# A change to a kernel

A Trainium2 kernel in raw Bass. Each change is traced through the code before it is run; then its result is given, and at the end why.

## The inputs

The reference program's inputs, by name, type and shape:

~~~text
x: float32 [4, 512, 512]
ctx_2048: float32 [4, 512, 512]
mask_Bx1xS2_ff0: float32 [4, 1, 512]
L0_attn_W_in: float32 [512, 1536]
L0_attn_b_in: float32 [1536]
L0_attn_W_out: float32 [512, 512]
L0_attn_b_out: float32 [512]
L0_attn_gamma: float32 [512]
L0_attn_beta: float32 [512]
L0_ffn_W_q: float32 [512, 128]
L0_ffn_keys: float32 [2, 64, 64]
L0_ffn_down_embed: float32 [1024, 512]
L0_ffn_up_embed: float32 [1024, 512]
L0_ffn_gate_w: float32 [512, 2048]
L0_ffn_up_w: float32 [512, 2048]
L0_ffn_down_w: float32 [2048, 512]
~~~

## The kernel

This version passes the check below. Parts that the changes do not touch are left out, as marked.

~~~python
from contextlib import ExitStack
import numpy as np
import concourse.bass as bass
from concourse import mybir
F32 = mybir.dt.float32
F32R = mybir.dt.float32r
BF16 = mybir.dt.bfloat16
I32 = mybir.dt.int32
U32 = mybir.dt.uint32
ALU = mybir.AluOpType
ACT = mybir.ActivationFunctionType
AX = mybir.AxisListType
P = 128
B, S, D = 4, 512, 512
KC = D // P
NT = B * S // P
TB = S // P
# ... lines 18 to 20 left out
GC = GF // P
NG = F // GF
NE, NK, TOPK, DQ = 1024, 64, 8, 64
LN_EPS = 1e-5
# ... lines 25 to 29 left out
UNITS = NG * TB
# ... lines 31 to 53 left out
        self.eng, self.sem, self.base, self.n = eng, sem, 0, 0
    def did(self, instruction):
        instruction.then_inc(self.sem, 1)
        self.n += 1
        return self.n
    def wait(self, n=None):
        self.eng.wait_ge(self.sem, self.base + (self.n if n is None else n))
def decoder_layer(nc, x, ctx, mask, w_in, b_in, w_out, b_out, gamma, beta, w_q, keys, down_embed, up_embed,
# ... lines 62 to 65 left out
    out_tiles = out.rearrange("b s d -> (b s) d").rearrange("(b k p h) d -> b k p (h d)", b=B, k=2, p=P)
# ... lines 67 to 73 left out
    with ExitStack() as whole:
        def sem(name):
            return whole.enter_context(nc.semaphore(name))
        def keep(name, shape, dt):
            return whole.enter_context(nc.sbuf_tensor(name, shape, dt))
        gu = [whole.enter_context(nc.psum_tensor(f"gu{i}", [P, 512], F32)) for i in range(4)]
        ob = [whole.enter_context(nc.psum_tensor(f"ob{i}", [P, 512], F32)) for i in range(4)]
        xall = keep("xall", [P, NT * D], F32)
# ... lines 82 to 84 left out
        neg_half = keep("neg_half", [P, 8], F32)
# ... lines 86 to 90 left out
        mv2 = keep("mv2", [P, TB, 2], F32)
        var2 = keep("var2", [P, TB], F32)
        rstd2 = keep("rstd2", [P, TB], F32)
        amax_x = keep("amax_x", [P, NT], F32)
        amax_c = keep("amax_c", [P, B], F32)
# ... lines 96 to 103 left out
        gate_s = [[w[:, 2 * s, D:3 * D].rearrange("p (c n) -> p c n", c=KC) for w in (w_hi, w_lo)] for s in range(2)]
        up_s = [[w[:, 2 * s + 1, D:3 * D].rearrange("p (c n) -> p c n", c=KC) for w in (w_hi, w_lo)] for s in range(2)]
        down_s = [[w[:, 2 * s:2 * s + GC, 0:D] for w in (w_hi, w_lo)] for s in range(2)]
        w_stage = [xhat[:, 2 * i:2 * i + 2].rearrange("p t n -> p (t n)") for i in range(2)]
        w_in_s = [sem("w_in0"), sem("w_in1")]
        whi_done, wlo_done, xm_in = sem("whi_done"), sem("wlo_done"), [sem(f"xm_in{b}") for b in range(B)]
# ... lines 110 to 120 left out
        with ExitStack() as first:
            def sb(name, shape, dt):
                return first.enter_context(nc.sbuf_tensor(name, shape, dt))
            wo_hi = sb("wo_hi", [P, KC, D], F32R)
            wo_lo = sb("wo_lo", [P, KC, D], F32R)
            stage = [sb(f"stage{i}", [P, KC * D], F32) for i in range(2)]
            xn_hi = sb("xn_hi", [P, KC, S], F32R)
            xn_lo = sb("xn_lo", [P, KC, S], F32R)
            xs = sb("xs", [P, 2, S], F32)
            qT = sb("qT", [P, KC, S], F32)
            y_hi = sb("y_hi", [P, KC, S], F32R)
            y_lo = sb("y_lo", [P, KC, S], F32R)
# ... lines 133 to 145 left out
            wgt = sb("wgt", [P, 2, 1], F32)
            ones_col = sb("ones_col", [P, 1], F32)
# ... lines 148 to 153 stand in the diff
            wq_raw, wo_raw = sem("wq_raw"), sem("wo_raw")
            gb_in, bq_in, bkv_in, hb_in = sem("gb_in"), sem("bq_in"), sem("bkv_in"), sem("hb_in")
            c_in, trig_in = sem("c_in"), sem("trig_in")
            w_hi_done, w_lo_done, wq_hi_done, wq_lo_done, wo_hi_done, wo_lo_done = (
                sem(n) for n in ("w_hi_done", "w_lo_done", "wq_hi_done", "wq_lo_done", "wo_hi_done", "wo_lo_done"))
            half_done = sem("half_done")
            var_ready, rstd_ready = sem("var_ready"), sem("rstd_ready")
            xhat_done, xt_mm, xs_done, hi_done, lo_done = sem("xhat_done"), sem("xt_mm"), sem("xs_done"), sem("hi_done"), sem("lo_done")
            kv_mm, kv_out, sq_done, wgt_ready, prod_done, asum_mm = (sem(n) for n in ("kv_mm", "kv_out", "sq_done", "wgt_ready", "prod_done", "asum_mm"))
            total_in, rsum_done, mix_mm, amul_done = sem("total_in"), sem("rsum_done"), sem("mix_mm"), sem("amul_done")
            qt_mm, qt_out, yhi_done, ylo_done = sem("qt_mm"), sem("qt_out"), sem("yhi_done"), sem("ylo_done")
# ... lines 165 to 171 stand in the diff
            CTX_ORDER = (B - 1, 0, 1, 2)
            def tile(j):
# ... lines 174 to 184 stand in the diff
                    sp.dma_start(xall[:, b * TB * D:(b + 1) * TB * D].rearrange("p (k n) -> p k n", k=2), x_tiles[b]).then_inc(x_in[b], 16)
                def load_ctx(b):
                    sp.dma_start(stage[1][:].rearrange("p (c n) -> p c n", c=KC), ctx_v[:, b]).then_inc(c_in, 16)
                sp.dma_start(xall[:, 0:2 * D], x_tiles[0][:, 0]).then_inc(x_half, 16)
                sp.dma_start(xall[:, 2 * D:4 * D], x_tiles[0][:, 1]).then_inc(x_in[0], 16)
                sp.dma_start(ident[:], consts[:, C_ID:C_ID + P]).then_inc(ident_in, 16)
                for c in range(KC):
                    sp.dma_start(w_stage_of(c), w_in_v[c][:, D:3 * D]).then_inc(w_raw[c], 16)
                sp.dma_start(b_kv[:], b_in[D:3 * D].partition_broadcast(P)).then_inc(bkv_in, 16)
# ... lines 194 to 217 left out
            def _(pool):
# ... lines 219 to 226 left out
                def add_bias(b):
                    pool.wait_ge(xhat_done, TB * (b + 1))
                    if b == 0:
                        pool.wait_ge(half_done, 1)
                    nc.gpsimd.dma_start(xall[:, b * TB * D:(b + 1) * TB * D].rearrange("p (t n) -> p t n", t=TB), half_bo[:].unsqueeze(1).broadcast_to([P, TB, D]),
                                        accum_op=ALU.add).then_inc(xb_in, 16)
# ... lines 233 to 245 left out
                def z_rstd(b):
                    pool.wait_ge(var2_ready, b + 1)
                    if b:
                        pool.wait_ge(x1_done, TB * b)
                    nc.gpsimd.tensor_tensor(rstd2[:], var2[:], neg_half[:, 0:TB], ALU.pow).then_inc(rstd2_ready, 1)
                x_rstd(0)
                for b in range(B):
                    if b >= 2:
                        z_rstd(b - 2)
                    weight(b, 0)
# ... lines 256 to 276 stand in the diff
                    act.dma_start(dst[:], src.rearrange("(c p) -> p c", p=P), allow_slow_non_contiguous=True).then_inc(count, 16)
                act.wait_ge(s_pool_const, 1)
                nc.scalar.activation(warm[:], neg_half[:, 0:1], ACT.Copy)
                def high_w(c):
                    act.wait_ge(w_raw[c], 16)
                    nc.scalar.activation(w_hi[:, c, D:3 * D], w_stage_of(c), ACT.Copy).then_inc(w_hi_done, 1)
# ... lines 283 to 288 left out
                def scaled_x(b, c):
                    j = KC * b + c
                    act.wait_ge(xt_mm, j + 1)
                    if j >= 2:
                        act.wait_ge(lo_done, j - 1)
                    nc.scalar.activation(xs[:, c % 2], ob[c % 2][:], ACT.Identity, scale=gam[:, c:c + 1], bias=bet[:, c:c + 1]).then_inc(xs_done, 1)
                def high_x(b, c):
                    act.wait_ge(xs_done, KC * b + c + 1)
                    if b and c == 0:
                        act.wait_ge(qt_mm, KC * b)
                    nc.scalar.activation(xn_hi[:, c], xs[:, c % 2], ACT.Copy).then_inc(hi_done, 1)
                def high(b, c):
                    scaled_x(b, c)
                    high_x(b, c)
                def squares(b, i):
# ... lines 304 to 316 left out
                def query(b, c):
                    act.wait_ge(qt_mm, KC * b + c + 1)
                    if b:
                        act.wait_ge(ylo_done, KC * (b - 1) + c + 1)
                    elif c == 0:
                        act.wait_ge(wq_lo_done, 1)
                        act.wait_ge(bq_in, 16)
                    nc.scalar.activation(qT[:, c], ob[2 + c % 2][:], ACT.Identity, bias=b_q[:, c:c + 1]).then_inc(qt_out, 1)
                def high_y(b, c):
# ... lines 326 to 336 stand in the diff
                        act.wait_ge(c_amax, B)
                        act.wait_ge(scale_done, 1)
# ... lines 339 to 341 left out
                    nc.scalar.activation(stage[1][:], stage[1][:], ACT.Copy, scale=scale_c[:, 0:1]).then_inc(c_scaled, 1)
                    act.wait_ge(c_scaled, n + 1)
                    nc.scalar.activation(stage[0][:].bitcast(BF16)[:, 0:KC * D], stage[1][:], ACT.Abs, scale=ROUND_TO_4_BITS).then_inc(c_y, 1)
# ... lines 345 to 354 left out
                for b in range(B):
# ... lines 356 to 363 left out
                    squares(b, 2)
                    if b:
# ... lines 366 to 396 stand in the diff
                def x_stats(b, tiles):
                    for i in tiles:
                        own.did(nc.vector.bn_stats(stat6[:, i], tile(b * TB + i)))
                def x_variance(b):
                    own.wait()
                    for i in range(TB):
                        own.did(nc.vector.bn_aggr(mv[:, b * TB + i], stat6[:, i]))
                    own.wait()
# ... lines 405 to 426 left out
                def low(b, c):
                    dve.wait_ge(hi_done, KC * b + c + 1)
                    nc.vector.tensor_tensor(xn_lo[:, c], xs[:, c % 2], xn_hi[:, c].bitcast(F32), ALU.subtract).then_inc(lo_done, 1)
                def ctx_amax(b):
                    dve.wait_ge(c_in, 16 * (b + 1))
                    nc.vector.tensor_reduce(amax_c[:, b:b + 1], stage[1][:], AX.X, ALU.max, apply_absolute_value=True).then_inc(c_amax, 1)
                def ctx_quantise(n):
                    b = CTX_ORDER[n]
                    dve.wait_ge(c_y, n + 1)
                    own.did(nc.vector.scalar_tensor_tensor(stage[1][:], stage[0][:].bitcast(BF16)[:, 0:KC * D], ROUND_SUBNORMAL, stage[1][:], ALU.max, ALU.add))
                    own.wait()
                    nc.vector.scalar_tensor_tensor(ctx_q[:, b * KC * D:(b + 1) * KC * D], stage[0][:].bitcast(BF16)[:, 0:KC * D], ROUND_SUBNORMAL, stage[1][:], ALU.max, ALU.subtract).then_inc(c_quant, 1)
                def largest(amax):
                    nc.vector.tensor_reduce(amax1[:, 0:1], amax, AX.X, ALU.max).then_inc(amax_t, 1)
# ... lines 441 to 460 left out
                def products(b, i):
# ... lines 462 to 472 left out
                    own.did(nc.vector.scalar_tensor_tensor(sinp.rearrange("p (n t) -> p n t", t=2), k_t[:, 0:ROT].rearrange("p (n t) -> p n t", t=2), w_t,
                                                           v_t[:, 0:ROT].rearrange("p (n t) -> p n t", t=2)[:, :, ::-1], ALU.mult, ALU.mult))
                    own.wait()
                    cos2 = trig[:, i, 0].unsqueeze(2).broadcast_to([P, P, 2])
                    sin2 = trig[:, i, 1].unsqueeze(2).broadcast_to([P, P, 2])
                    own.did(nc.vector.tensor_tensor(cosp.rearrange("p (n t) -> p n t", t=2), both[:, 0:ROT].rearrange("p (n t) -> p n t", t=2), cos2, ALU.mult))
                    nc.vector.tensor_tensor(sinp.rearrange("p (n t) -> p n t", t=2), sinp.rearrange("p (n t) -> p n t", t=2), sin2, ALU.mult).then_inc(prod_done, 1)
                def multiplier(b):
# ... lines 481 to 491 stand in the diff
                    dve.wait_ge(xb_in, 16 * (b + 1))
                    nc.vector.scalar_tensor_tensor(tile(j), tile(j), 2.0, att_bank(b, i)[:], ALU.mult, ALU.add).then_inc(z_done, 1)
                    dve.wait_ge(z_done, j + 1)
                    own.did(nc.vector.bn_stats(stat6[:, i], tile(j)))
                def variance(tiles):
                    own.wait()
                    for i in tiles:
                        own.did(nc.vector.bn_aggr(mv2[:, i], stat6[:, i]))
# ... lines 500 to 514 stand in the diff
                x_stats(0, (2, 3))
                x_variance(0)
                normalise(0)
                for c in range(KC):
                    low_w(c)
                    low(0, c)
                dve.wait_ge(bkv_in, 16)
                dve.wait_ge(trig_in, 16)
                for b in range(B):
                    if b >= 2:
                        ctx_quantise(2 * b - 4)
                    add_kv_bias(b, 0)
                    if b == 0:
                        add_kv_bias(b, 1)
                        low_wq()
# ... lines 530 to 547 stand in the diff
                        multiplier(b - 1)
                        for c in range(KC):
# ... lines 550 to 561 stand in the diff
                    products(b, 2)
                    if b == 0:
# ... lines 564 to 614 stand in the diff
                scale_all(scale_x, 1)
                first_steps.append(own.base + own.n)
            @block.tensor
            def _(pe):
                def three(dst, lhs_hi, lhs_lo, rhs_hi, rhs_lo, start, stop):
                    nc.tensor.matmul(dst, lhs_hi, rhs_hi, start=start, stop=False)
                    nc.tensor.matmul(dst, lhs_hi, rhs_lo, start=False, stop=False)
                    return nc.tensor.matmul(dst, lhs_lo, rhs_hi, start=False, stop=stop)
# ... lines 623 to 628 left out
                def transposes(b, c):
# ... lines 630 to 633 left out
                    for i in range(TB):
                        if c == 0:
                            pe.wait_ge(xhat_done, TB * b + i + 1)
                        last = nc.tensor.transpose(ob[c % 2][:, i * P:(i + 1) * P], xhat[:, i, c * P:(c + 1) * P], ident[:])
                    last.then_inc(xt_mm, 1)
                def key_value(b, i, k):
# ... lines 640 to 646 left out
                    cols = slice(i * P, (i + 1) * P)
                    for part, w in ((0, w_hi), (1, w_lo)):
                        for n in range(2):
                            nc.tensor.matmul(gu[2 * (i % 2) + n][:], xn_hi[:, k, cols], w[:, k, (1 + n) * D:(2 + n) * D], start=(k == 0 and part == 0), stop=False)
                    for n in range(2):
                        last = nc.tensor.matmul(gu[2 * (i % 2) + n][:], xn_lo[:, k, cols], w_hi[:, k, (1 + n) * D:(2 + n) * D], start=False, stop=(k == KC - 1))
# ... lines 653 to 664 stand in the diff
                    nc.tensor.matmul(ob[1][:, 0:2], mix[:, 2], rsum[:, 6:8], start=False, stop=False, skip_group_check=True)
                    nc.tensor.matmul(ob[1][:, 2:4], ident[:], rsum[:, 2:4], start=False, stop=True, skip_group_check=True).then_inc(mix_mm, 1)
# ... lines 667 to 672 stand in the diff
                        pe.wait_ge(qt_out, KC * (b - 1) + 3 + c)
                    if b == 0 and c == 0:
                        pe.wait_ge(wq_lo_done, 1)
                    for k in range(KC):
# ... lines 677 to 696 stand in the diff
                transposes(0, 1)
                transposes(0, 2)
# ... lines 699 to 705 left out
                for b in range(B):
                    if b:
# ... lines 708 to 710 left out
                        token_sums(b - 1)
                    for k in range(KC):
                        key_value(b, 2, k)
                    if b:
# ... lines 715 to 720 stand in the diff
                        gather_largest(0)
                    query(b, 1)
                    if b == 1:
                        spread(0)
# ... lines 725 to 749 stand in the diff
                    for c in range(KC):
                        last = nc.tensor.transpose(gu[i][:, c * P:(c + 1) * P], xall[:, i * D + c * P:i * D + (c + 1) * P], ident[:])
                    last.then_inc(x1t_mm, 1)
                for i in range(TB):
                    attention(LAST, i)
                pe.wait_ge(z_done, NT - 3)
                gather_largest(1)
                spread(1)
        with ExitStack() as second:
            def sb(name, shape, dt):
                return second.enter_context(nc.sbuf_tensor(name, shape, dt))
# ... lines 761 to 778 left out
            denom = sb("denom", [P, NT], F32)
# ... lines 780 to 782 left out
            stat6b = sb("stat6b", [P, 2, TB, 6], F32)
# ... lines 784 to 789 stand in the diff
            ctx_f32 = ctx_q[:].bitcast(F32)
            qT = ctx_f32[:, 0:NT * P]
            routing = ctx_f32[:, NT * P:2 * NT * P].rearrange("p (b k s h n) -> p b k s h n", b=B, k=2, s=2, h=2)
# ... lines 793 to 801 left out
            key_in, x2_out, row_in, x2_in = sem("key_in"), [sem(f"x2_out{b}") for b in range(B)], sem("row_in"), [sem("x2_in0"), sem("x2_in1")]
            y_scaled, y_done, q_done, cross_mm, z2_done, v3_ready, r3_ready, x2_done, x2t_mm, h2_done, l2_done = (
                sem(n) for n in ("y_scaled", "y_done", "q_done", "cross_mm", "z2_done", "v3_ready", "r3_ready", "x2_done", "x2t_mm", "h2_done", "l2_done"))
            gate_mm, up_mm, silu_done, mid_done, hhi_done, hlo_done, down_mm, acc_done = (
                sem(n) for n in ("gate_mm", "up_mm", "silu_done", "mid_done", "hhi_done", "hlo_done", "down_mm", "acc_done"))
            query_mm, query_out, route_mm, route_out, soft_in, exp_done = (sem(n) for n in ("query_mm", "query_out", "route_mm", "route_out", "soft_in", "exp_done"))
# ... lines 808 to 813 stand in the diff
            def x1t_bank(b, i):
# ... lines 815 to 817 left out
            PICKS = [(t, k) for t in range(NT) for k in range(TOPK + 1)]
# ... lines 819 to 829 left out
            def _(sp):
# ... lines 831 to 872 left out
                waiting += [(unit_of_dot((TOPK + 1) * (t - 1) - 1), 1, t, 0) for t in range(2, NT)]
                for _, tokens, a, r in sorted(waiting):
                    if tokens:
# ... lines 876 to 887 stand in the diff
                return ap if r == 2 else ap.rearrange("p c n -> p (c n)")
            def stage_of(r, slot):
                if r == 2:
                    return w_stage[slot].rearrange("p (c n) -> p c n", c=GC)
                return w_stage[slot][:, 0:KC * P] if r == 3 else w_stage[slot]
            @block.gpsimd
            def _(pool):
                own = Steps(pool, s_psteps)
                own.base, own.n = 0, TB * B
                def low_w(m, g_set, r, slot):
                    pool.wait_ge(whi_done, m + 1)
                    hi, lo = parts(g_set, r)
                    nc.gpsimd.tensor_tensor(flat(lo, r), stage_of(r, slot), flat(hi, r).bitcast(F32), ALU.subtract).then_inc(wlo_done, 1)
                def low_h(n, c):
                    pool.wait_ge(hhi_done, GC * n + c + 1)
                    hi, lo = h_of(n)
# ... lines 904 to 943 left out
                def final_power(b):
                    pool.wait_ge(var_out, b + 1)
                    nc.gpsimd.tensor_tensor(rstd3[:, b % 2], var3[:, b % 2], neg_half[:, 0:TB], ALU.pow).then_inc(rstd_out, 1)
# ... lines 947 to 950 left out
                for n in range(BODY, UNITS):
# ... lines 952 to 957 left out
                        low_w(m, (n // TB + 1) % 2, n % TB - 1, m % 2)
# ... lines 959 to 965 stand in the diff
                    act.wait_ge(w_in_s[slot], 16 * ((m - slot) // 2 + 1))
# ... lines 967 to 969 left out
                    elif r == 2:
# ... lines 971 to 973 left out
                    hi = parts(g_set, r)[0]
# ... lines 975 to 1050 left out
                for n in range(BODY, UNITS):
# ... lines 1052 to 1057 left out
                    if n % TB and n // TB + 1 < NG:
                        g, r = n // TB + 1, n % TB - 1
# ... lines 1060 to 1065 stand in the diff
                own.base, own.n = 0, first_steps[0]
                def quantise(b, tiles):
                    for i in tiles:
# ... lines 1069 to 1076 left out
                def residual(b, tiles):
                    for i in tiles:
                        j = TB * b + i
                        dve.wait_ge(cross_mm, j + 1)
                        dve.wait_ge(xm_in[b], 16)
                        nc.vector.scalar_tensor_tensor(tile(j), ob[i][:], unscale[:], tile(j), ALU.mult, ALU.add).then_inc(z2_done, 1)
                        dve.wait_ge(z2_done, j + 1)
                        own.did(nc.vector.bn_stats(stat6[:, i], tile(j)))
                def variance(ready):
                    own.wait()
                    for i in range(TB):
                        own.did(nc.vector.bn_aggr(mv2[:, i], stat6[:, i]))
                    own.wait()
                    nc.vector.tensor_scalar(var2[:], mv2[:, :, 1], LN_EPS, None, ALU.add).then_inc(ready, 1)
# ... lines 1091 to 1244 left out
                def add_down(unit, i):
                    dve.wait_ge(down_mm, TB * unit + i + 1)
                    j = TB * (unit % TB) + i
                    nc.vector.tensor_tensor(tile(j), ob[i][:], tile(j), ALU.add).then_inc(acc_done, 1)
                def final_stats(b, i):
                    dve.wait_ge(acc_done, TB * (UNITS - TB + b) + i + 1)
                    own.did(nc.vector.bn_stats(stat6b[:, b % 2, i], tile(TB * b + i)))
                def final_variance(b):
                    own.wait()
                    for i in range(TB):
                        own.did(nc.vector.bn_aggr(mv3[:, b % 2, i], stat6b[:, b % 2, i]))
                    own.wait()
                    if b >= 2:
                        dve.wait_ge(rstd_out, b - 1)
                    nc.vector.tensor_scalar(var3[:, b % 2], mv3[:, b % 2, :, 1], LN_EPS, None, ALU.add).then_inc(var_out, 1)
                def final_normalise(b):
                    dve.wait_ge(rstd_out, b + 1)
                    for i in range(TB):
                        nc.vector.tensor_scalar(tile(TB * b + i), tile(TB * b + i), mv3[:, b % 2, i, 0:1], rstd3[:, b % 2, i:i + 1], ALU.subtract, ALU.mult).then_inc(y_out, 1)
                for n in range(BODY, UNITS):
# ... lines 1265 to 1273 left out
                    for i in range(TB):
                        add_down(n - 1, i)
                        if n > UNITS - TB:
                            final_stats(n - (UNITS - TB) - 1, i)
                    if n > UNITS - TB:
# ... lines 1279 to 1292 stand in the diff
                    nc.tensor.matmul(dst, lhs[0], rhs[0], start=start, stop=False)
                    nc.tensor.matmul(dst, lhs[0], rhs[1], start=False, stop=False)
                    return nc.tensor.matmul(dst, lhs[1], rhs[0], start=False, stop=stop)
                def transposes(b, tiles, bank, count, free, ready=None):
                    for i in tiles:
# ... lines 1298 to 1300 left out
                        for c in range(KC):
                            j = TB * b + i
                            last = nc.tensor.transpose(gu[bank(i)][:, c * P:(c + 1) * P], xall[:, j * D + c * P:j * D + (c + 1) * P], ident[:])
                        last.then_inc(count, 1)
                def cross(b, free):
                    for i in range(TB):
                        free(i)
                        pe.wait_ge(q_done, TB * b + i + 1)
                        for c in range(KC):
                            last = nc.tensor.matmul(ob[i][:], x_q[:, i, c], ctx_q[:, (b * KC + c) * D:(b * KC + c + 1) * D], start=(c == 0), stop=(c == KC - 1))
                        last.then_inc(cross_mm, 1)
                def gate_up(n, g_set, tb, c, w_loads, between=None):
                    cols = slice(tb * S, (tb + 1) * S)
# ... lines 1314 to 1316 left out
                    for k in range(KC):
                        last = three(gu[2 * c][:], [w[:, k, fs] for w in gate_s[g_set]], (x2_hi[:, k, cols], x2_lo[:, k, cols]), k == 0, k == KC - 1)
# ... lines 1319 to 1323 left out
                    for k in range(KC):
                        last = three(gu[2 * c + 1][:], [w[:, k, fs] for w in up_s[g_set]], (x2_hi[:, k, cols], x2_lo[:, k, cols]), k == 0, k == KC - 1)
# ... lines 1326 to 1429 left out
~~~

## The check

Each version is built for the chip and then run in the instruction-level simulator with its race detector on. The run must end, and the outputs must be finite and agree with the reference within bounds. A version can fail by a data race, a semaphore race, a deadlock, NaN or inf, wrong values, a read of memory that it has not written, or a refusal by the build. The simulator fills memory that was never written with NaN and refuses most reads of bytes that still belong to an earlier tile. The race detector takes semaphore waits and drains, with what follows from them, as order. Queue order serves between TensorE's matmuls and transposes, except in the row-tile case below; on another engine it does not order a compute instruction's write after an earlier compute instruction's read, whatever the distance. It also counts as data races, when nothing orders them, two engines on one PSUM bank and 32-partition quadrant, reads included; two matmuls from different row tiles of one tiling mode into one bank and quadrant; and two Pool instructions in which different Q7 cores both read or both write the same 16 partitions, the cores being counted from each operand's start partition. A wait on an engine's compute instruction covers its earlier compute instructions. Most reads of SBUF or PSUM bytes last written under another tensor's name are refused, padding included.

## Change 1, to the kernel above

~~~diff
--- before.py
+++ after.py
@@ -148,6 +148,7 @@
             rsum = sb("rsum", [P, 8], F32)
             amul = sb("amul", [P, KC], F32)
             warm = sb("warm", [P, 1], F32)
+            minus_m2 = sb("minus_m2", [P, TB], F32)
             x_in = [sem(f"x_in{b}") for b in range(B)]
             x_half = sem("x_half")
             w_raw = [sem(f"w_raw{c}") for c in range(KC)]
@@ -165,7 +166,7 @@
             att_mm, xb_in, z_done, var2_ready, rstd2_ready = (sem(n) for n in ("att_mm", "xb_in", "z_done", "var2_ready", "rstd2_ready"))
             c_amax, c_scaled, c_y, c_quant = (sem(n) for n in ("c_amax", "c_scaled", "c_y", "c_quant"))
             amax_t, amax_b = sem("amax_t"), sem("amax_b")
-            x1_done = sem("x1_done")
+            x1_done, x1_centred, x1_scaled, minus_ready, x1_shifted = (sem(n) for n in ("x1_done", "x1_centred", "x1_scaled", "minus_ready", "x1_shifted"))
             arow_done, scale_done = sem("arow_done"), sem("scale_done")
             block = first.enter_context(nc.Block())
             LAST = B - 1
@@ -174,11 +175,10 @@
                 return xall[:, j * D:(j + 1) * D]
             def w_stage_of(c):
                 return stage[c // 2][:, (c % 2) * 2 * D:(c % 2 + 1) * 2 * D]
+            LAST_MAXIMA = (0, 1, 3, 2)
             def att_bank(b, i):
-                return ob[(2 + i) % TB] if b == LAST else ob[2 + i % 2]
+                return ob[(2 + i) % TB] if b >= LAST - 1 else ob[2 + i % 2]
             scale_bank = (ob[1], ob[2])
-            def y_of(b):
-                return (xn_hi, xn_lo) if b == LAST else (y_hi, y_lo)
             @block.sync
             def _(sp):
                 def load_x(b):
@@ -256,21 +256,29 @@
                     if b < LAST:
                         x_rstd(b + 1)
                     weight(b, 1)
+                    if b:
+                        add_bias(b - 1)
                     weight(b, 2)
                     add_products(b, 1)
                     add_products(b, 2)
                     weight(b, 3)
                     add_products(b, 3)
-                    add_bias(b)
-                for s, part in enumerate((gate_s[0], up_s[0])):
-                    pool.wait_ge(whi_done, s + 1)
-                    nc.gpsimd.tensor_tensor(part[1], w_stage[s].rearrange("p (c n) -> p c n", c=KC), part[0].bitcast(F32), ALU.subtract).then_inc(wlo_done, 1)
+                add_bias(LAST)
+                def minus_mean2(cols):
+                    nc.gpsimd.tensor_scalar(minus_m2[:, cols], mv2[:, cols, 0], -1.0, None, ALU.mult).then_inc(minus_ready, 1)
+                def last_z_rstd(cols):
+                    nc.gpsimd.tensor_tensor(rstd2[:, cols], var2[:, cols], neg_half[:, cols], ALU.pow).then_inc(rstd2_ready, 1)
+                pool.wait_ge(x1_done, TB * (LAST - 1))
+                pool.wait_ge(var2_ready, LAST)
+                minus_mean2(slice(0, TB))
+                last_z_rstd(slice(0, TB))
                 add_mask(0)
-                z_rstd(2)
                 for i in range(TB):
+                    pool.wait_ge(x1_scaled, i + 1)
                     pool.wait_ge(var2_ready, LAST + i + 1)
-                    pool.wait_ge(x1_done, TB * (LAST - 1) + i + 1)
-                    nc.gpsimd.tensor_tensor(rstd2[:, i:i + 1], var2[:, i:i + 1], neg_half[:, 0:1], ALU.pow).then_inc(rstd2_ready, 1)
+                    if i < TB - 1:
+                        minus_mean2(slice(i, i + 1))
+                    last_z_rstd(slice(i, i + 1))
             @block.scalar
             def _(act):
                 for dst, src, count in ((gam, gamma, gb_in), (bet, beta, gb_in), (b_q, b_in[0:D], bq_in)):
@@ -326,11 +334,9 @@
                     act.wait_ge(qt_out, KC * b + c + 1)
                     if c == 0:
                         act.wait_ge(amul_done, b + 1)
-                        if b == LAST:
-                            act.wait_ge(qt_mm, KC * B)
-                        elif b:
+                        if b:
                             act.wait_ge(att_mm, TB * b)
-                    nc.scalar.activation(y_of(b)[0][:, c], qT[:, c], ACT.Copy, scale=amul[:, c:c + 1]).then_inc(yhi_done, 1)
+                    nc.scalar.activation(y_hi[:, c], qT[:, c], ACT.Copy, scale=amul[:, c:c + 1]).then_inc(yhi_done, 1)
                 def ctx_scale(n):
                     act.wait_ge(c_in, 16 * (B + n))
                     if n == 0:
@@ -366,31 +372,56 @@
                         for c in range(KC):
                             high_y(b - 1, c)
                     if b == LAST:
-                        squares(b, 3)
+                        break
                     query(b, 0)
                     query(b, 1)
-                    if b < LAST:
-                        squares(b, 3)
-                    if b == LAST:
-                        act.wait_ge(kv_mm, NT)
-                        for s, part in enumerate((gate_s[0], up_s[0])):
-                            act.wait_ge(w_in_s[s], 16)
-                            nc.scalar.activation(part[0], w_stage[s].rearrange("p (c n) -> p c n", c=KC), ACT.Copy).then_inc(whi_done, 1)
+                    squares(b, 3)
                     query(b, 2)
-                    if b < LAST:
-                        scaled_x(b + 1, 0)
-                        scaled_x(b + 1, 1)
+                    scaled_x(b + 1, 0)
+                    scaled_x(b + 1, 1)
                     query(b, 3)
-                    if b < LAST:
-                        high_x(b + 1, 0)
-                        high_x(b + 1, 1)
-                        high(b + 1, 2)
-                        high(b + 1, 3)
+                    high_x(b + 1, 0)
+                    high_x(b + 1, 1)
+                    high(b + 1, 2)
+                    high(b + 1, 3)
                     if b in (1, 2):
                         ctx_scale(2 * b - 2)
+                def centre_x1(b, i):
+                    j = TB * b + i
+                    act.wait_ge(minus_ready, 1 + (i + 1 if b == LAST else 0))
+                    nc.scalar.activation(tile(j), tile(j), ACT.Identity, bias=minus_m2[:, i:i + 1]).then_inc(x1_centred, 1)
+                def scale_x1(b, i):
+                    j = TB * b + i
+                    act.wait_ge(rstd2_ready, LAST + (i + 1 if b == LAST else 0))
+                    if b == LAST:
+                        act.wait_ge(x1_done, TB * b + LAST_MAXIMA.index(i) + 1)
+                    else:
+                        act.wait_ge(x1_centred, i + 1)
+                    nc.scalar.activation(tile(j), tile(j), ACT.Copy, scale=rstd2[:, i:i + 1]).then_inc(x1_scaled, 1)
+                squares(LAST, 3)
+                act.wait_ge(kv_mm, NT)
+                for s, part in enumerate((gate_s[0], up_s[0])):
+                    act.wait_ge(w_in_s[s], 16)
+                    nc.scalar.activation(part[0], w_stage[s].rearrange("p (c n) -> p c n", c=KC), ACT.Copy).then_inc(whi_done, 1)
+                query(LAST, 0)
+                query(LAST, 1)
+                for i in range(2):
+                    centre_x1(LAST - 1, i)
+                    scale_x1(LAST - 1, i)
                 copy_sums(LAST)
+                query(LAST, 2)
+                for i in range(2, TB):
+                    centre_x1(LAST - 1, i)
+                    scale_x1(LAST - 1, i)
+                query(LAST, 3)
                 for c in range(KC):
                     high_y(LAST, c)
+                for i in range(TB - 1):
+                    centre_x1(LAST, i)
+                    if i:
+                        scale_x1(LAST, i - 1)
+                for i in LAST_MAXIMA[2:]:
+                    scale_x1(LAST, i)
             @block.vector
             def _(dve):
                 own = Steps(dve, s_steps)
@@ -481,11 +512,10 @@
                     dve.wait_ge(mix_mm, b + 1)
                     nc.vector.tensor_scalar(amul[:], ob[1][:, 0:KC], 0.5, 0.5, ALU.mult, ALU.add).then_inc(amul_done, 1)
                 def low_y(b, c):
-                    hi, lo = y_of(b)
                     dve.wait_ge(yhi_done, KC * b + c + 1)
                     if c == 0:
                         dve.wait_ge(amul_done, b + 1)
-                    nc.vector.scalar_tensor_tensor(lo[:, c], qT[:, c], amul[:, c:c + 1], hi[:, c].bitcast(F32), ALU.mult, ALU.subtract).then_inc(ylo_done, 1)
+                    nc.vector.scalar_tensor_tensor(y_lo[:, c], qT[:, c], amul[:, c:c + 1], y_hi[:, c].bitcast(F32), ALU.mult, ALU.subtract).then_inc(ylo_done, 1)
                 def residual(b, i):
                     j = TB * b + i
                     dve.wait_ge(att_mm, j + 1)
@@ -500,15 +530,28 @@
                     own.wait()
                     a, e = tiles[0], tiles[-1] + 1
                     nc.vector.tensor_scalar(var2[:, a:e], mv2[:, a:e, 1], LN_EPS, None, ALU.add).then_inc(var2_ready, 1)
+                def largest_x1(j):
+                    nc.vector.tensor_reduce(amax_x[:, j:j + 1], tile(j), AX.X, ALU.max, apply_absolute_value=True).then_inc(x1_done, 1)
                 def finish_x1(b, i):
                     j = TB * b + i
-                    if b == LAST:
-                        dve.wait_ge(rstd2_ready, LAST + i + 1)
-                    else:
-                        dve.wait_ge(rstd2_ready, b + 1)
+                    dve.wait_ge(rstd2_ready, b + 1)
                     own.did(nc.vector.tensor_scalar(tile(j), tile(j), mv2[:, i, 0:1], rstd2[:, i:i + 1], ALU.subtract, ALU.mult))
                     own.wait()
-                    nc.vector.tensor_reduce(amax_x[:, j:j + 1], tile(j), AX.X, ALU.max, apply_absolute_value=True).then_inc(x1_done, 1)
+                    largest_x1(j)
+                def largest_late(i):
+                    dve.wait_ge(x1_scaled, i + 1)
+                    largest_x1(TB * (LAST - 1) + i)
+                def largest_centred(i):
+                    dve.wait_ge(x1_centred, TB + i + 1)
+                    largest_x1(TB * LAST + i)
+                def shift_last():
+                    j = TB * LAST + TB - 1
+                    nc.vector.tensor_scalar(tile(j), tile(j), mv2[:, TB - 1, 0:1], None, ALU.subtract).then_inc(x1_shifted, 1)
+                    dve.wait_ge(x1_shifted, 1)
+                    largest_x1(j)
+                def low_ffn(s, part):
+                    dve.wait_ge(whi_done, s + 1)
+                    nc.vector.tensor_tensor(part[1], w_stage[s].rearrange("p (c n) -> p c n", c=KC), part[0].bitcast(F32), ALU.subtract).then_inc(wlo_done, 1)
                 dve.wait_ge(x_half, 16)
                 x_stats(0, (0, 1))
                 dve.wait_ge(x_in[0], 16)
@@ -530,18 +573,23 @@
                         products(b, 0)
                     if b < LAST:
                         next_stats(b + 1)
+                    else:
+                        for i in range(TB):
+                            finish_x1(1, i)
                     if b == 0:
                         dve.wait_ge(hb_in, 16)
                         nc.vector.tensor_scalar(half_bo[:], half_bo[:], 0.5, None, ALU.mult).then_inc(half_done, 1)
-                    if b == 1:
-                        ctx_amax(1)
                     if b:
                         add_kv_bias(b, 1)
                         products(b, 0)
+                    if b == 1:
+                        ctx_amax(2)
                     if b < LAST:
                         normalise(b + 1)
                     if b == 1:
-                        ctx_amax(2)
+                        ctx_amax(3)
+                        dve.wait_ge(c_amax, B)
+                        largest(amax_c[:])
                     add_kv_bias(b, 2)
                     products(b, 1)
                     if b:
@@ -550,12 +598,8 @@
                             low_y(b - 1, c)
                     else:
                         low_wo()
-                    if b == 1:
-                        ctx_amax(3)
-                        dve.wait_ge(c_amax, B)
-                        largest(amax_c[:])
-                    if b >= 2:
-                        ctx_quantise(2 * b - 3)
+                    if b == 2:
+                        ctx_quantise(1)
                     add_kv_bias(b, 3)
                     if b == 1:
                         scale_row(0)
@@ -564,51 +608,59 @@
                         ctx_amax(0)
                     if b == 1:
                         scale_all(scale_c, 0)
+                    if b == 2:
+                        for i in range(TB):
+                            finish_x1(0, i)
                     if b == LAST:
+                        break
+                    if b:
                         products(b, 3)
-                    if b >= 2:
-                        for i in range(TB):
-                            finish_x1(b - 2, i)
-                    if 0 < b < LAST:
-                        products(b, 3)
-                    if b < LAST:
-                        low(b + 1, 0)
-                        low(b + 1, 1)
+                    low(b + 1, 0)
+                    low(b + 1, 1)
                     if b:
                         residual(b - 1, 0)
-                    if b < LAST:
-                        low(b + 1, 2)
-                        low(b + 1, 3)
+                    low(b + 1, 2)
+                    low(b + 1, 3)
                     if b == 0:
                         products(b, 3)
-                    if b:
-                        residual(b - 1, 1)
-                        if b == LAST:
-                            multiplier(LAST)
-                            low_y(LAST, 0)
-                            low_y(LAST, 1)
-                        residual(b - 1, 2)
-                        if b == LAST:
-                            low_y(LAST, 2)
-                            low_y(LAST, 3)
-                        residual(b - 1, 3)
+                        ctx_amax(1)
+                    if b:
+                        for i in range(1, TB):
+                            residual(b - 1, i)
                         variance(range(TB))
-                finish_x1(2, 0)
-                finish_x1(2, 1)
+                residual(LAST - 1, 0)
+                products(LAST, 3)
+                for i in range(1, TB):
+                    residual(LAST - 1, i)
+                variance(range(TB))
+                ctx_quantise(3)
+                for s, part in enumerate((gate_s[0], up_s[0])):
+                    low_ffn(s, part)
+                multiplier(LAST)
+                largest_late(0)
+                largest_late(1)
+                largest_late(2)
+                for c in range(KC):
+                    low_y(LAST, c)
+                largest_late(3)
                 residual(LAST, 0)
+                dve.wait_ge(rstd2_ready, LAST)
                 variance((0,))
-                finish_x1(2, 2)
-                finish_x1(2, 3)
                 residual(LAST, 1)
                 variance((1,))
-                finish_x1(LAST, 0)
+                largest_centred(0)
                 residual(LAST, 2)
                 variance((2,))
-                finish_x1(LAST, 1)
+                largest_centred(1)
                 residual(LAST, 3)
                 variance((3,))
-                finish_x1(LAST, 2)
-                finish_x1(LAST, 3)
+                shift_last()
+                largest_centred(2)
+                dve.wait_ge(rstd2_ready, LAST + TB)
+                own.wait()
+                dve.wait_ge(x1_done, NT)
+                own.did(nc.vector.tensor_tensor(amax_x[:, TB * LAST:NT], amax_x[:, TB * LAST:NT], rstd2[:], ALU.mult))
+                own.wait()
                 dve.wait_ge(x1_done, NT)
                 largest(amax_x[:])
                 scale_row(1)
@@ -653,12 +705,16 @@
                     if k == KC - 1:
                         last.then_inc(kv_mm, 1)
                 def token_sums(b):
+                    if b == LAST:
+                        pe.wait_ge(z_done, TB * (b - 1) + 3)
                     pe.wait_ge(total_in, 16 * 3 * (b + 1))
                     pe.wait_ge(prod_done, TB * b + 1)
                     for c in range(8):
                         last = nc.tensor.matmul(ob[0][:, c:c + 1], total[:, c * P:(c + 1) * P], ones_col[:], start=(c == 0), stop=(c == 7), skip_group_check=True)
                     last.then_inc(asum_mm, 1)
                 def mix_sums(b):
+                    if b == LAST:
+                        pe.wait_ge(z_done, TB * (b - 1) + 4)
                     pe.wait_ge(rsum_done, b + 1)
                     nc.tensor.matmul(ob[1][:, 0:2], mix[:, 0], rsum[:, 0:2], start=True, stop=False, skip_group_check=True)
                     nc.tensor.matmul(ob[1][:, 0:2], mix[:, 1], rsum[:, 4:6], start=False, stop=False, skip_group_check=True)
@@ -667,6 +723,8 @@
                 def query(b, c):
                     if c >= 2:
                         pe.wait_ge(qt_out, KC * b + c - 1)
+                    elif b == LAST:
+                        pe.wait_ge(z_done, TB * (b - 1) + 1 + c)
                     elif b >= 2:
                         pe.wait_ge(z_done, TB * (b - 2) + 3 + c)
                     elif b:
@@ -677,20 +735,21 @@
                         last = three(ob[2 + c % 2][:], w_hi[:, k, c * P:(c + 1) * P], w_lo[:, k, c * P:(c + 1) * P], xn_hi[:, k], xn_lo[:, k], k == 0, k == KC - 1)
                     last.then_inc(qt_mm, 1)
                 def attention(b, i):
-                    hi, lo = y_of(b)
-                    if b == LAST:
-                        if i < 2:
-                            pe.wait_ge(z_done, TB * (b - 1) + 3 + i)
-                        elif i == 3:
-                            pe.wait_ge(amul_done, B)
+                    if b < LAST - 1:
+                        if i >= 2:
+                            pe.wait_ge(z_done, TB * b + i - 1)
+                        else:
+                            pe.wait_ge(qt_out, KC * (b + 1) + 3 + i)
                     elif i >= 2:
-                        pe.wait_ge(z_done, TB * b + i - 1)
+                        pe.wait_ge(*((rsum_done, b + 1), (amul_done, b + 1))[i - 2])
+                    elif b == LAST:
+                        pe.wait_ge(qt_out, KC * b + 3 + i)
                     else:
-                        pe.wait_ge(qt_out, KC * (b + 1) + 3 + i)
+                        pe.wait_ge(z_done, TB * (b - 1) + 3 + i)
                     for k in range(KC):
                         if i == 0:
                             pe.wait_ge(ylo_done, KC * b + k + 1)
-                        last = three(att_bank(b, i)[:], hi[:, k, i * P:(i + 1) * P], lo[:, k, i * P:(i + 1) * P], wo_hi[:, k], wo_lo[:, k], k == 0, k == KC - 1)
+                        last = three(att_bank(b, i)[:], y_hi[:, k, i * P:(i + 1) * P], y_lo[:, k, i * P:(i + 1) * P], wo_hi[:, k], wo_lo[:, k], k == 0, k == KC - 1)
                     last.then_inc(att_mm, 1)
                 pe.wait_ge(ident_in, 16)
                 transposes(0, 0)
@@ -715,6 +774,8 @@
                         mix_sums(b - 1)
                     for k in range(KC):
                         key_value(b, 3, k)
+                    if b == LAST:
+                        break
                     query(b, 0)
                     if b == 1:
                         pe.wait_ge(amul_done, 1)
@@ -725,25 +786,26 @@
                     query(b, 2)
                     if b == 1:
                         pe.wait_ge(scale_done, 1)
-                    if b < LAST:
-                        transposes(b + 1, 0)
-                        transposes(b + 1, 1)
+                    transposes(b + 1, 0)
+                    transposes(b + 1, 1)
                     query(b, 3)
                     if b == 1:
                         pe.wait_ge(wo_lo_done, 1)
                     if b:
                         attention(b - 1, 0)
-                    if b < LAST:
-                        transposes(b + 1, 2)
-                        transposes(b + 1, 3)
-                    if b == LAST:
-                        token_sums(LAST)
-                    if b:
-                        attention(b - 1, 1)
-                        if b == LAST:
-                            mix_sums(LAST)
-                        attention(b - 1, 2)
-                        attention(b - 1, 3)
+                    transposes(b + 1, 2)
+                    transposes(b + 1, 3)
+                    if b:
+                        for i in range(1, TB):
+                            attention(b - 1, i)
+                for i in range(TB):
+                    attention(LAST - 1, i)
+                query(LAST, 0)
+                query(LAST, 1)
+                token_sums(LAST)
+                query(LAST, 2)
+                mix_sums(LAST)
+                query(LAST, 3)
                 pe.wait_ge(x1_done, TB)
                 for i in range(TB):
                     pe.wait_ge(kv_out, NT - 1 + i // 2)
@@ -784,6 +846,7 @@
             mv3 = sb("mv3", [P, 2, TB, 2], F32)
             var3 = sb("var3", [P, 2, TB], F32)
             rstd3 = sb("rstd3", [P, 2, TB], F32)
+            minus_mean = sb("minus_mean", [P, TB], F32)
             y_q = [scratch[:, i * D:(i + 1) * D] for i in range(TB)]
             m_q = [half[:, i * D:(i + 1) * D] for half in (scratch[:, 7 * D:8 * D].bitcast(BF16), x2_tok[0][:].bitcast(BF16)) for i in range(2)]
             x_q = scratch[:, 4 * D:6 * D].bitcast(BF16).rearrange("p (t c n) -> p t c n", t=TB, c=KC)
@@ -808,6 +871,7 @@
             idx_ready, row_got, dot_done, gate_done, coef_done, pick_done = sem("idx_ready"), [sem(f"row_got{k}") for k in range(TOPK)], sem("dot_done"), sem("gate_done"), sem("coef_done"), sem("pick_done")
             key_zero, rows_clear = sem("key_zero"), sem("rows_clear")
             var_out, rstd_out, y_out, stored = sem("var_out"), sem("rstd_out"), sem("y_out"), sem("stored")
+            minus_done, centred, y_act = sem("minus_done"), sem("centred"), sem("y_act")
             block = second.enter_context(nc.Block())
             def tile(j):
                 return xall[:, bass.ds(j * D, D)]
@@ -876,12 +940,19 @@
                         load_x2(a)
                     else:
                         load(load_index(a, r), a, r)
-                for b in range(B):
+                for b in range(B - 1):
                     for k in range(2):
-                        sp.wait_ge(y_out, TB * b + 2 * k + 2)
+                        if b == B - 2:
+                            sp.wait_ge(y_act, 2 * k + 2)
+                        else:
+                            sp.wait_ge(y_out, TB * b + 2 * k + 2)
                         j = TB * b + 2 * k
                         sp.dma_start(out_tiles[b, k], xall[:, j * D:(j + 2) * D]).then_inc(stored, 16)
-                sp.wait_ge(stored, 16 * 2 * B)
+                for i in range(TB):
+                    sp.wait_ge(y_out, TB * (B - 2) + i + 1)
+                    j = TB * (B - 1) + i
+                    sp.dma_start(out_tiles[B - 1, i // 2][:, (i % 2) * D:(i % 2 + 1) * D], xall[:, j * D:(j + 1) * D]).then_inc(stored, 16)
+                sp.wait_ge(stored, 16 * (2 * (B - 1) + TB))
             def parts(g_set, r):
                 return (gate_s[g_set], up_s[g_set], down_s[g_set], wq_s)[r]
             def flat(ap, r):
@@ -959,7 +1030,9 @@
                     if n > UNITS - TB:
                         final_power(n - (UNITS - TB) - 1)
                     follow(n, 2)
-                final_power(B - 1)
+                for at, cols in enumerate((slice(0, 1), slice(1, 2), slice(2, 4))):
+                    pool.wait_ge(var_out, B + at)
+                    nc.gpsimd.tensor_tensor(rstd3[:, (B - 1) % 2, cols], var3[:, (B - 1) % 2, cols], neg_half[:, cols], ALU.pow).then_inc(rstd_out, 1)
             @block.scalar
             def _(act):
                 def high_w(m, g, g_set, r, slot):
@@ -1060,6 +1133,13 @@
                         m = load_index(g, r)
                         high_w(m, g, g % 2, r, m % 2)
                     experts(n, 2)
+                b = B - 2
+                act.wait_ge(rstd_out, b + 1)
+                act.wait_ge(minus_done, 1)
+                for i in range(TB):
+                    nc.scalar.activation(tile(TB * b + i), tile(TB * b + i), ACT.Identity, bias=minus_mean[:, i:i + 1]).then_inc(centred, 1)
+                    act.wait_ge(centred, i + 1)
+                    nc.scalar.activation(tile(TB * b + i), tile(TB * b + i), ACT.Copy, scale=rstd3[:, b % 2, i:i + 1]).then_inc(y_act, 1)
             @block.vector
             def _(dve):
                 own = Steps(dve, s_steps)
@@ -1279,14 +1359,32 @@
                         final_variance(n - (UNITS - TB) - 1)
                     dve.wait_ge(acc_done, TB * n)
                     experts(n, 2)
+                nc.vector.tensor_scalar(minus_mean[:], mv3[:, (B - 2) % 2, :, 0], -1.0, None, ALU.mult).then_inc(minus_done, 1)
+                def last_variance(tiles):
+                    own.wait()
+                    for i in tiles:
+                        own.did(nc.vector.bn_aggr(mv3[:, (B - 1) % 2, i], stat6b[:, (B - 1) % 2, i]))
+                    own.wait()
+                    a, e = tiles[0], tiles[-1] + 1
+                    nc.vector.tensor_scalar(var3[:, (B - 1) % 2, a:e], mv3[:, (B - 1) % 2, a:e, 1], LN_EPS, None, ALU.add).then_inc(var_out, 1)
+                def last_normalise(i):
+                    j = TB * (B - 1) + i
+                    dve.wait_ge(rstd_out, B + min(i, 2))
+                    nc.vector.tensor_scalar(tile(j), tile(j), mv3[:, (B - 1) % 2, i, 0:1], rstd3[:, (B - 1) % 2, i:i + 1], ALU.subtract, ALU.mult).then_inc(y_out, 1)
                 add_down(UNITS - 1, 0)
                 final_stats(B - 1, 0)
-                final_normalise(B - 2)
+                add_down(UNITS - 1, 1)
+                final_stats(B - 1, 1)
+                last_variance((0,))
+                add_down(UNITS - 1, 2)
+                final_stats(B - 1, 2)
+                last_variance((1,))
+                last_normalise(0)
+                add_down(UNITS - 1, 3)
+                final_stats(B - 1, 3)
+                last_variance((2, 3))
                 for i in range(1, TB):
-                    add_down(UNITS - 1, i)
-                    final_stats(B - 1, i)
-                final_variance(B - 1)
-                final_normalise(B - 1)
+                    last_normalise(i)
             @block.tensor
             def _(pe):
                 def three(dst, lhs, rhs, start, stop):
~~~

### Trace

1. The diff, hunk by hunk.
- First block: adds `minus_m2` [P,4], four semaphores (`x1_centred`, `x1_scaled`, `minus_ready`, `x1_shifted`) and `LAST_MAXIMA`. `att_bank` rotates over ob2, ob3, ob0, ob1 for batches 2 and 3. `y_of` goes.
- Pool: `add_bias(b-1)` moves after `weight(b, 1)`; the FFN low parts leave; `minus_mean2` and `last_z_rstd` arrive.
- ACT: `high_y` always uses y_hi. The last batch is unrolled, with `centre_x1` and `scale_x1`.
- DVE: `ctx_amax`, `largest`, `ctx_quantise(3)` and `finish_x1` move; `largest_late`, `largest_centred`, `shift_last`, `low_ffn` and the amax product are new.
- PE: new waits in `token_sums`, `mix_sums`, `query` and `attention`; reordered tail.
- Second block: `minus_mean`, three semaphores, ACT normalises batch 2, batch 3 goes tile by tile, and its stores are split.

2. PSUM banks of batch 2. `attention(2,0)` and `(2,1)` take ob2 and ob3 after z_done 7 and 8, which are tiles 6 and 7, the residuals that read those banks for batch 1. `(2,2)` takes ob0 after rsum_done 3 and `(2,3)` takes ob1 after amul_done 3. These are the readers of the token and mix sums of batch 2.

3. Then `query(3,0)` writes ob2 after z_done 9, and `query(3,1)` writes ob3 after 10. `token_sums(3)` needs ob0: 8+3 = 11, the residual of tile 10. `mix_sums(3)` needs ob1: 12. `attention(3,i)` waits qt_out 15 and 16, rsum_done 4, amul_done 4. Every reuse has its reader's count.

4. y_hi and y_lo reuse in batch 3. Does ACT overwrite y_hi under `attention(2)`? `act.wait_ge(att_mm, TB * b)` is 12, which covers all of it. `low_y` follows yhi_done 13, so y_lo is covered too. amul is rewritten by `multiplier(3)` after mix_mm 4. That follows rsum_done 4, and `copy_sums(3)` stands after `high_y(2)` on ACT. DVE's own earlier amul reads are covered by the `own.wait()` in `variance`.

5. `add_bias` shares xb_in. Can `xb_in >= 48` be met by batch 3's increments? `residual(2,0)` now waits before `products(3,3)`, which Pool's `add_products(3,3)` presumably follows (its body is left out), and only then comes `add_bias(3)`. Batches 0 and 1: `add_bias(1)` follows `weight(2,1)`, which needs batch 2's keys from DVE after `residual(0,*)`. The half-bias wait is still at b == 0 of the helper, issued in trip 1.

6. mv2, var2, rstd2. Batches 0 and 1: rstd2_ready 1 and 2; `finish_x1(0)` gives x1_done 1..4 and runs in trip 2; `finish_x1(1)` gives 5..8 in trip 3. Pool's `z_rstd(1)` waits var2_ready 2 and x1_done 4, both available. Batch 2: Pool waits x1_done 8 and var2_ready 3, so old rstd2 readers are finished. It gives minus_ready 1 and rstd2_ready 3.

7. May DVE overwrite mv2 column 0 while Pool negates it? `dve.wait_ge(rstd2_ready, LAST)` stands before `variance((0,))` and covers both Pool instructions. Pool later overwrites minus_m2 and rstd2 column i only after x1_scaled i+1, ACT's last use of that column for batch 2.

8. Counts of batch 3. minus_ready is 2, 3, 4 for i = 0..2 against `1 + i + 1`. rstd2_ready is 4..7. x1_centred 5, 6, 7 match `TB + i + 1`. x1_done: `largest_late` makes 9..12; then tile 12 gives 13, tile 13 gives 14, tile 15 (`shift_last`) gives 15, tile 14 gives 16. `LAST_MAXIMA.index` gives 13, 14, 16 for i = 0, 1, 2 and 15 for i = 3, so each scaling comes after its own maximum.

9. Values: batch 3's maxima are of centred data and are multiplied by positive rstd2, [P,4] against columns 12..15. The DVE waits rstd2_ready 7 and x1_done 16 first, then `own.wait()` before `largest`. Batch 2 maxima are of fully scaled tiles.

10. Cycle search. ACT stops in `centre_x1(2,0)` for Pool, which needs variance of batch 2; DVE reaches it without more of ACT than squares(3,3) and `high_y(2)`, both earlier. PE's `mix_sums(3)` needs `copy_sums(3)`, which follows `scale_x1(2,1)`; that needs only Pool. DVE's `multiplier(3)` needs mix_mm 4; `query(3,2)` needs qt_out 13, already issued on ACT. `largest_late(2)` needs x1_scaled 3, after ACT's query 2. Pool's `add_mask(0)` may wait for the batch 0 transposes (body left out); PE reaches those after `query(3,3)`, and ACT has rstd2_ready 3 before it. No ring closes.

11. Context moves. `ctx_amax` keeps the order 0, 1, 2, 3, but with 1, 2 and 3 earlier. Does SP load them without waiting on later DVE work? SP's lines 194 to 217 are left out, so this cannot be closed from print. Quantisation keeps n = 0, 1, 2, 3, and n = 3 needs only count 3 for its load.

12. FFN low parts on DVE: `whi_done` s+1 follows ACT's `kv_mm NT`, so w_lo has no reader left in those columns; remaining queries use columns 0:D. Inputs are SBUF fp32 and legal. wlo_done still totals 2.

13. Second block. `minus_mean` reads mv3 slot 0, aggregated by `final_variance(2)` with an `own.wait()` behind it. ACT waits rstd_out 3 and minus_done 1; the latter covers DVE's adds and stats of batch 2. Each Copy waits its own centred count. SP uses y_act 2 and 4.

14. Batch 3: var_out is 4, 5, 6, met by Pool's `B + at`. rstd_out 4, 5, 6 meets `B + min(i, 2)`. Slot 1 of var3 was read for batch 1 before rstd_out 2. `final_normalise(1)` presumably waited for it in the loop part left out, since the tail held only B-2 and B-1. y_out is 9..12 against `TB * (B - 2) + i + 1`. Halves of `out_tiles[3, i // 2]` match the p, h layout. The stored total is 16·(6+4), ten DMAs.

15. Each bn_aggr and in-place normalise follows an `own.wait()` that covers the bn_stats of its tile. New SBUF is 16 bytes a partition in each block.

16. Weighing: no fault is found in the printed lines. The riskiest new access is DVE's overwrite of mv2 for batch 3 beside Pool's negation, closed by `dve.wait_ge(rstd2_ready, LAST)`. What remains is a possible hang from the earlier `ctx_amax` calls against unseen SP order. A pass is the forecast.

Verdict before the run: it passes the check (chance of passing: 82 in 100).

### Result

The version passed the check.

## Why change 1 passed

A near version failed with a data race:

~~~text
RaceCondition: Single-core race (core 0)
READ(xall) without proper synchronization with prior op WRITE(xall) which is Activation instruction #132, but this READ is only synchronized with Activation instructions through #130.
Prior Instruction I-593 : ACT Activation wait:S[minus_ready]>=4 out=[dt.float32@xall_set+7168:[[8192, 128], [1, 512]]] in=[dt.float32@xall_set+7168:[[8192, 128], [1, 512]], dt.float32@minus_m2_set+2:[[4, 128], [1, 1]], 1, 0] func=ActivationFunctionType.Identity  update:S[x1_centred]++1
[cut]
~~~

From that version to this one:

~~~diff
--- before.py
+++ after.py
@@ -176,4 +176,5 @@
             def w_stage_of(c):
                 return stage[c // 2][:, (c % 2) * 2 * D:(c % 2 + 1) * 2 * D]
+            LAST_MAXIMA = (0, 1, 3, 2)
             def att_bank(b, i):
                 return ob[(2 + i) % TB] if b >= LAST - 1 else ob[2 + i % 2]
@@ -394,5 +395,5 @@
                     act.wait_ge(rstd2_ready, LAST + (i + 1 if b == LAST else 0))
                     if b == LAST:
-                        act.wait_ge(x1_done, TB * b + i + 1)
+                        act.wait_ge(x1_done, TB * b + LAST_MAXIMA.index(i) + 1)
                     else:
                         act.wait_ge(x1_centred, i + 1)
@@ -420,5 +421,5 @@
                     if i:
                         scale_x1(LAST, i - 1)
-                for i in range(2, TB):
+                for i in LAST_MAXIMA[2:]:
                     scale_x1(LAST, i)
             @block.vector
~~~

The easiest place to break was the in-place pair on ACT for tile 14. `centre_x1(LAST, 2)` writes it, then `scale_x1(LAST, 2)` reads and rewrites it. For batch 3 the scaling waits on `rstd2_ready` and `x1_done`, not on `x1_centred`. The Pool instruction behind that `rstd2_ready` count does not wait for this centring, so the order after it must come through DVE and `x1_done`. DVE issues `shift_last()` before `largest_centred(2)`, so x1_done 15 belongs to tile 15 and 16 to tile 14. `LAST_MAXIMA.index(2)` is 3, which gives 16. That increment follows DVE's wait for x1_centred 7, the centring of tile 14.

The near version waited `TB * b + i + 1`, or 15. By then DVE had waited only for x1_centred 6. The message names the write at xall+7168 = 14·512, wait minus_ready>=4, ACT #132. The read is ordered only through #130, which fits `centre_x1(LAST, 1)`, two before it in the printed ACT order. The read is cut off; it is likely `scale_x1(LAST, 2)`. The wait for 15 also left DVE's maximum read of tile 14 unordered with the scaling's write (not run separately).

The deciding rule is in the message and the check: ACT queue order alone does not count as order between these two instructions, and a semaphore chain or an explicit drain must cover the earlier write.

On a chip. No chip run of this version is shown, and a pass in the simulator leaves that open.

The trace in hindsight. The forecast was right. Step 8 decided it: x1_done 13, 14, 16, 15 for i = 0, 1, 2, 3 recounts correctly. It closes only the scaling against its own maximum. It does not say that the same count carries the order from ACT's centring write to ACT's scaling read, through DVE's x1_centred wait. Step 16 names mv2 as the riskiest access instead.

Step 11's "count 3 for its load" has no printed line; the printed waits for n = 3 include c_in 112, c_scaled 4 and c_y 4. Steps 5, 10, 11 and 14 rested on left-out lines. The pass settles, for the simulator, step 11's doubt over SP's order and step 10's over `add_mask(0)`.

To carry over. When work on one tile is split between two engines and one tile is taken out of order, match each wait to the increment of that tile. Then check that this increment also follows the waiting engine's own earlier write to the tile.
